# A change to a kernel

A Trainium2 kernel in Tile. Each change is traced through the code before it is run; then its result is given, and at the end why.

## The inputs

From the reference program:

~~~python
kernel_name = 'mk_adj_preln_d1_adj_256_c98efe'
def setup_inputs(seed: int = 0):
    np.random.seed(seed)
    _w = jnp.asarray
    def _rec_inputs():
        import jax
        import jax.numpy as jnp
        _gk = jax.random.key(seed)
        x = 7.22e-05 + 1 * jax.random.normal(jax.random.fold_in(_gk, 1), (32, 512, 256), jnp.float32)
        _w = (1.0 + jnp.arange(512, dtype=jnp.float32)) ** -0.5
        _w = _w / _w.mean()
        _pij = jnp.clip(0.0625 * _w[:, None] * _w[None, :], 0.0, 1.0)
        _a = jax.random.uniform(jax.random.fold_in(_gk, 2), (32, 512, 512)) < _pij
        _a = jnp.logical_or(_a, jnp.swapaxes(_a, -1, -2))
        _a = jnp.logical_or(_a, jnp.eye(512, dtype=bool))
        _af = _a.astype(jnp.float32)
        adj = _af
        return x, adj
    x, adj = _rec_inputs()
    def _L0_gnn_setup():
        import jax, jax.numpy as jnp
        import numpy as np
        from jax import lax
        DIM = 256
        EPS = 1e-05
        def _bn(h, g, b, m, v):
            scale = g / jnp.sqrt(v + EPS)
            return h * scale[None, :, None] + (b - m * scale)[None, :, None]
        def _conv1d(h, w, pad):
            return lax.conv_general_dilated(h, w, window_strides=(1,), padding=[(pad, pad)], dimension_numbers=('NCH', 'OIH', 'NCH'))
        key = jax.random.key(seed)
        ks = jax.random.split(key, 16)
        bs, n, d = (16, 2048, DIM)
        s = 0.05
        return {'x': jax.random.normal(ks[0], (bs, n, d), jnp.float32), 'mask': jnp.ones((bs, n, n), jnp.float32), 'w_se': jax.random.normal(ks[1], (3, d), jnp.float32) * s, 'b_se': jnp.zeros((3,), jnp.float32), 'conv1_w': jax.random.normal(ks[2], (d, d, 1), jnp.float32) * s, 'bn1_g': jnp.ones((d,), jnp.float32), 'bn1_b': jnp.zeros((d,), jnp.float32), 'bn1_m': jnp.zeros((d,), jnp.float32), 'bn1_v': jnp.ones((d,), jnp.float32), 'conv2_w': jax.random.normal(ks[3], (d, d, 17), jnp.float32) * s, 'bn2_g': jnp.ones((d,), jnp.float32), 'bn2_b': jnp.zeros((d,), jnp.float32), 'bn2_m': jnp.zeros((d,), jnp.float32), 'bn2_v': jnp.ones((d,), jnp.float32), 'w_msg': jax.random.normal(ks[4], (d, d), jnp.float32) * s, 'b_msg': jnp.zeros((d,), jnp.float32), 'w_ih': jax.random.normal(ks[5], (3 * d, 2 * d), jnp.float32) * s, 'b_ih': jnp.zeros((3 * d,), jnp.float32), 'w_hh': jax.random.normal(ks[6], (3 * d, d), jnp.float32) * s, 'b_hh': jnp.zeros((3 * d,), jnp.float32)}
    _L0_gnn_all = _L0_gnn_setup()
    _L0_gnn_in = {k: v for k, v in _L0_gnn_all.items() if k in ('w_se', 'b_se', 'conv1_w', 'bn1_g', 'bn1_b', 'bn1_m', 'bn1_v', 'conv2_w', 'bn2_g', 'bn2_b', 'bn2_m', 'bn2_v', 'w_msg', 'b_msg', 'w_ih', 'b_ih', 'w_hh', 'b_hh', )}
    del _L0_gnn_all
    return {
        "x": x,
        "adj": adj,
        "L0_gnn_w_se": _L0_gnn_in["w_se"],
        "L0_gnn_b_se": _L0_gnn_in["b_se"],
        "L0_gnn_conv1_w": _L0_gnn_in["conv1_w"],
        "L0_gnn_bn1_g": _L0_gnn_in["bn1_g"],
        "L0_gnn_bn1_b": _L0_gnn_in["bn1_b"],
        "L0_gnn_bn1_m": _L0_gnn_in["bn1_m"],
        "L0_gnn_bn1_v": _L0_gnn_in["bn1_v"],
        "L0_gnn_conv2_w": _L0_gnn_in["conv2_w"],
        "L0_gnn_bn2_g": _L0_gnn_in["bn2_g"],
        "L0_gnn_bn2_b": _L0_gnn_in["bn2_b"],
        "L0_gnn_bn2_m": _L0_gnn_in["bn2_m"],
        "L0_gnn_bn2_v": _L0_gnn_in["bn2_v"],
        "L0_gnn_w_msg": _L0_gnn_in["w_msg"],
        "L0_gnn_b_msg": _L0_gnn_in["b_msg"],
        "L0_gnn_w_ih": _L0_gnn_in["w_ih"],
        "L0_gnn_b_ih": _L0_gnn_in["b_ih"],
        "L0_gnn_w_hh": _L0_gnn_in["w_hh"],
        "L0_gnn_b_hh": _L0_gnn_in["b_hh"],
    }
~~~

## The kernel

This version passes the check below. Parts that the changes do not touch are left out, as marked.

~~~python
from contextlib import ExitStack
import concourse.bass as bass
import concourse.tile as tile
from concourse import mybir
from concourse.masks import make_identity
from concourse._compat import with_exitstack
F32 = mybir.dt.float32
AF = mybir.ActivationFunctionType
ALU = mybir.AluOpType
PSUM = bass.MemoryType.PSUM
P = 128
EPS = 1e-5
# ... lines 13 to 24 left out
from itertools import islice
G = 4
U = 29
Q = 18
STARTS = (0, 116, 252, 388, 523, 658, 793, 928)
NG = len(STARTS) - 1
UG = max(j - i for i, j in zip(STARTS, STARTS[1:]))
PER = (STARTS[-1] - STARTS[1]) / (NG - 1) / U
# ... lines 33 to 38 stand in the diff
def kernel_body(
    ctx: ExitStack,
    tc: tile.TileContext,
    x: bass.AP,
    adj: bass.AP,
# ... lines 44 to 50 left out
    w_ih: bass.AP,
    w_hh: bass.AP,
    out: bass.AP,
):
    nc = tc.nc
    B, N, D = x.shape
    NT = N // P
    ND = D // P
# ... lines 59 to 62 left out
    const = ctx.enter_context(tc.tile_pool(name="const", bufs=1))
    front = ctx.enter_context(tc.tile_pool(name="front", bufs=2))
    cv = ctx.enter_context(tc.tile_pool(name="cv", bufs=1))
    dram = ctx.enter_context(tc.tile_pool(name="dram", bufs=1, space=bass.MemoryType.DRAM))
    acc = ctx.enter_context(tc.tile_pool(name="acc", bufs=3, space=PSUM))
# ... lines 68 to 71 left out
    late = None
    now = 5.0
    LAG = 0.6
# ... lines 75 to 91 left out
    def matmul(ps, lhsT, rhs, **more):
        nonlocal now
        now += max(0.223, 0.005 + elements(ps) / 600.0)
        nc.tensor.matmul(ps, lhsT, rhs, **more)
# ... lines 96 to 100 left out
        for _ in range(n):
# ... lines 102 to 108 left out
    def later(t, f):
        LATER.append((t, f))
        LATER.sort(key=lambda e: e[0])
    def settle():
        while LATER:
            LATER.pop(0)[1]()
# ... lines 115 to 125 left out
    XS, HT, HB, HR, HR_AT, HG, XN, XR = {}, {}, {}, {}, {}, {}, {}, {}
# ... lines 127 to 133 left out
    def fetch(b, xs=None):
        XS[b] = front.tile([P, NT, D], F32, name="x_sb", bufs=2) if xs is None else xs
        step = NT // 2 if b == 0 else NT
# ... lines 137 to 148 left out
            HR[b] = front.tile([P, ND, N], F32, name="hT", bufs=2)
            nc.sync.dma_start(HR[b], HD[b])
            HR_AT[b] = now + 8.0
    def load_graph(b):
        if b < B and b not in HG and begun > b:
            settle_stores()
            HG[b] = front.tile([P, ND, N], F32, name="hTg", bufs=1)
            nc.sync.dma_start(HG[b], HD[b])
    def load_gates(b):
        if b >= B or b in HB:
            return
        settle_stores()
        HB[b] = late.tile([P, ND, N], F32, name="hTb", bufs=2)
        nc.sync.dma_start(HB[b], HD[b])
        HB_AT[b] = now + 8.0
    def load_conv(b):
        if b < B and b not in XC and evacuated.get(b, 1e9) <= now:
            XC[b] = late.tile([P, ND, N], F32, name="xconv", bufs=2)
            nc.sync.dma_start(XC[b], CD[b])
            XC_AT[b] = now + 7.0
    def residual(b):
        if b not in XC or b in RES or now < max(XC_AT.get(b, 1e9), HB_AT.get(b, 1e9)):
            return
        dve.tensor_tensor(XC[b], XC[b], HB[b], op=ALU.add)
        RES[b] = 1e9
        def relu():
            act.activation(XC[b], XC[b], AF.Relu)
            RES[b] = act.free + LAG
        later(dve.free + 0.3, relu)
    def load_sums(b, d):
        if b < B and (b, d) not in XN:
# ... lines 180 to 185 stand in the diff
    nc.sync.dma_start(vec, vecs)
    w1 = const.tile([P, ND, D], F32)
    nc.sync.dma_start(w1, conv1_w)
    prep_ctx = ExitStack()
    prep = prep_ctx.enter_context(tc.tile_pool(name="prep", bufs=1))
    wraw = prep.tile([P, ND, 2, 3, 3, D], F32)
    nc.gpsimd.memset(wraw[:, :, 0, 0, 0, :], 0.0)
    wflat = wraw.rearrange("p i a b c o -> p i (a b c) o")
    wmsg = const.tile([P, ND, D + 3], F32)
    bmsg = const.tile([P, D + 3], F32)
# ... lines 196 to 199 left out
    def rsqrt(dst, var):
        n = dst.shape[-1]
        t = front.tile([P, 4], F32, name="veps")
        dve.tensor_scalar(t[:, :n], var, EPS, None, op0=ALU.add)
        nc.gpsimd.tensor_tensor(dst, t[:, :n], mhalf[:, :n], op=ALU.pow)
    def bn_affine(name):
        g, bb, m, v = (vec[:, _COL[f"{name}_{k}"] : _COL[f"{name}_{k}"] + ND] for k in "gbmv")
        sc = const.tile([P, ND], F32, name=f"{name}_scale")
        sh = const.tile([P, ND], F32, name=f"{name}_shift")
        rs = front.tile([P, ND], F32, name="bn_rs")
        rsqrt(rs, v)
        dve.tensor_tensor(sc, g, rs, op=ALU.mult)
        t = front.tile([P, ND], F32, name="bn_t")
        dve.tensor_tensor(t, m, sc, op=ALU.mult)
        dve.tensor_tensor(sh, bb, t, op=ALU.subtract)
        return sc, sh
    h1 = const.tile([P, Q * RV], F32)
    def input_of(g):
        return h1[:, : Q * sizes(g)[3]].rearrange("p (q i v) -> p q i v", q=Q, i=ND)
    def zeros(g):
        at = input_of(g)
        for b in range(B + 1):
            v = U * b - STARTS[g]
            if 0 <= v <= sizes(g)[0]:
                nc.gpsimd.memset(at[:, : Q if v == sizes(g)[0] else LEAD, :, v : v + 1], 0.0)
                if v > 0:
                    nc.gpsimd.memset(at[:, Q - 1 : Q, :, v - 1 : v], 0.0)
    zeros(0)
    class Graphs:
        def __init__(self):
            self.masks, self.asked = {}, 0
            self.aug = front.tile([P, NT, 5], F32, name="aug", bufs=1)
            self.augr = front.tile([P, NT, 4, 32], F32, name="augr", bufs=1)
            self.augl = front.tile([P, NT, 32], F32, name="augl", bufs=1)
# ... lines 234 to 236 left out
            self.left = front.tile([P, P], F32, name="left", bufs=1)
            self.right = front.tile([P, N], F32, name="right", bufs=1)
        def ask(self, more):
            for k in range(self.asked, min(self.asked + more, NT * B)):
                b, c = k // NT, k % NT
# ... lines 242 to 245 left out
                for g in range(P // 32 if b >= TURNED else 0):
                    at = c * P + 32 * g
# ... lines 248 to 253 left out
    def norm(b):
# ... lines 255 to 259 left out
        step = NT // 2 if b == 0 else NT
# ... lines 261 to 291 left out
            HT[b] = front.tile([P, ND, N], F32, name="hT", bufs=2)
        ps = bank()
# ... lines 294 to 299 left out
    def conv1(g, b, o):
        hT = HT[b] if g == 0 else HR[b]
        v0, at = U * b - STARTS[g], input_of(g)
        first, last = max(0, -v0), min(U, sizes(g)[0] - v0)
        n0 = Q * first - LEAD if first else 0
        n1 = Q * last + LEAD if last < U else N
        ps = bank()
# ... lines 307 to 311 left out
        parts = [
# ... lines 313 to 326 left out
    def fives(src, n, rv, new, again=None):
        flat = src.rearrange("p q e -> p (q e)")
        def get(k, some=n):
            return src[:, k : k + 3 * some - 2 : 3, :]
        def sub(dst, a, b):
            some = n if a < 3 else n - 1
            dve.tensor_tensor(dst[:, :some, :], get(a, some), get(b, some), op=ALU.subtract)
            if a > 2:
                at = [src[:, 3 * n - 3 + b, :], flat[:, (b - 3) * rv + 1 : (b - 2) * rv + 1]]
                dve.tensor_tensor(
                    dst[:, some, :], flat[:, (a - 3) * rv + 1 : (a - 2) * rv + 1], at[b > 2],
                    op=ALU.subtract,
                )
        def less2(dst, a, b):
            dve.scalar_tensor_tensor(dst, a, -2.0, b, op0=ALU.mult, op1=ALU.add)
        d1 = new()
        sub(d1, 3, 1)
        yield d1
        t = new()
        sub(t, 2, 0)
        yield None
        less2(t, t, d1)
        yield t
        if not again:
            t = new()
        sub(t, 4, 2)
        yield None
        less2(t, d1, t)
        yield t
        f2 = new()
        sub(f2, 3, 2)
        yield None
        t = new()
        sub(t, 2, 1)
        yield None
        less2(t, t, f2)
        yield t
        less2(f2, get(1), f2)
        yield f2
    def phases(name, n, rv, bufs):
        t = cv.tile([P, n * RV], F32, name=name, bufs=bufs)
        return t[:, : n * rv].rearrange("p (q e) -> p q e", e=rv)
    def operands(g):
        rv = sizes(g)[3]
        h = h1[:, : Q * rv].rearrange("p (q e) -> p q e", q=Q)
# ... lines 372 to 378 stand in the diff
        d02 = bass.AP(d0.tensor, d0.offset, [d0.ap[0], (1, 2), (1, rv)])
        dve.tensor_tensor(
            xd, d02, x2[:, 1:2, :].to_broadcast([P, 2, rv]), op=ALU.subtract
        )
        return xd
    WD = [dram.tile([P, 3, ND, D], F32, name=f"wd{n}") for n in range(25)]
    def taps_of(get, new, inplace):
        t = new()
        dve.scalar_tensor_tensor(t, get(1), 2.0, get(0), op0=ALU.mult, op1=ALU.add)
        dve.scalar_tensor_tensor(t, get(2), 4.0, t, op0=ALU.mult, op1=ALU.add)
        yield t
        yield get(0)
        yield get(2)
        t = new()
        dve.tensor_tensor(t, get(0), get(1), op=ALU.subtract)
        dve.tensor_tensor(t, t, get(2), op=ALU.add)
        yield t
        s = t if inplace else new()
# ... lines 397 to 403 stand in the diff
        taken += 1
        return cv.tile([P, ND, D], F32, name="w", bufs=RING)
    def weights_first():
        outer = [
            taps_of(
                lambda k, i=i: wraw[:, i, :, :, k, :],
                lambda i=i: prep.tile([P, 2, 3, D], F32, name=f"g{i}", bufs=1),
# ... lines 411 to 414 left out
        for j1 in ORDER:
            g = []
            for o in outer:
                g.append(next(o))
                yield 0.0
            inner = [
                taps_of(
                    lambda k, i=i: g[i][:, :, k, :],
                    lambda i=i: prep.tile([P, 2, D], F32, name=f"gg{i}", bufs=2),
# ... lines 424 to 477 left out
    def summed(g):
        nonlocal read
        y = None
        _, nh, nz, _ = sizes(g)
        def columns(name, **more):
            return cv.tile([P, NZ], F32, name=name, **more)[:, :nz]
        def add(dst, a, b, op=ALU.add):
            SUMS.append((sums_at, lambda: dve.tensor_tensor(dst, a, b, op=op)))
# ... lines 486 to 504 left out
        for j1 in ORDER:
# ... lines 506 to 525 left out
            add(n2, n1, n2, ALU.subtract)
            more(n1, n1, 2.0, n2, ALU.subtract)
            add(zends, zends, n1[:, None, :].to_broadcast([P, 2, nz]))
            more(z[:, 1, :], n3, 2.0, n2)
            read = summed_to + len(SUMS)
            if j1 == 3:
                def first(z=z):
                    nonlocal y
                    y = cv.tile([P, 9 * NZ], F32, name="y")[:, : 9 * nz].rearrange("p (e f n) -> p e f n", e=3, f=3)
                    for f in range(3):
                        later(dve.free + 0.1, lambda f=f: act.activation(
                            y[:, :, f], z, AF.Copy, scale=float(1 << f)
                        ))
                SUMS.append((None, first))
            elif j1 in (0, 4):
                onto(j1 // 2, z)
            else:
                for f in range(3):
                    onto(f, z, ALU.subtract if (f, j1) == (1, 2) else ALU.add)
        SUMS.append((sums_at, lambda: EVAC.extend(
            (dve.free + 0.3, y, g, b, o) for b in batches(g) for o in range(ND)
        )))
        yield
    EVAC, PARTS = [], []
    def batches(g):
# ... lines 551 to 557 stand in the diff
        v0 = U * b - STARTS[g]
        first, last = max(0, -v0), min(U, nu - v0)
        c = o * nu + v0 + first
        ys = y.rearrange("p e f (h n) -> p (e f) h n", h=2)
        if g == 0 and b < 2:
            if o == 0:
                XC[b] = late.tile([P, ND, N], F32, name="xconv", bufs=2)
            full = N // Q
            for dst, src in (
                (XC[b][:, o, : Q * full].rearrange("p (u h k) -> p k h u", h=2, k=9), ys[:, :, :, c : c + full]),
                (XC[b][:, o, Q * full :], ys[:, : N - Q * full, 0, c + full]),
            ):
                act.activation(
                    dst, src, AF.Identity, bias=bn2_sh[:, o : o + 1], scale=bn2_sc[:, o : o + 1]
                )
# ... lines 573 to 579 stand in the diff
            AF.Identity, bias=bn2_sh[:, o : o + 1], scale=bn2_sc[:, o : o + 1],
        )
        act.free += 0.7
        PARTS.append(act.free + 5.0)
        n0, n1 = Q * first, min(Q * last, N)
        later(act.free + 0.4, lambda: nc.gpsimd.dma_start(CD[b][:, o, n0:n1], part[:, : n1 - n0]))
# ... lines 586 to 593 stand in the diff
    wide = in_product = exp_waits = False
    pair = None
    freed, made, made_at, bank_at = -1, 0, 0.0, 0.0
    def all_operands():
        for g in range(NG):
            yield from operands(g)
    xs = all_operands()
    def operand_some():
        nonlocal freed
        if len(X2) >= min(at_product + 1 + AHEAD, 25 * NG) or len(X2) >= 25 * made:
# ... lines 604 to 607 left out
        if got is not None:
            X2.append(got)
            X_AT.append(dve.free + LAG)
            if len(X2) % 25 == 21:
                freed = len(X2) // 25
        return True
# ... lines 614 to 620 stand in the diff
    def convolution():
        nonlocal at_product, cps, wide, in_product, pair
        def product(ps, *terms, clear=(True, True)):
            for o in range(ND):
                pairs = [
                    (w[k][:, i, o * P : (o + 1) * P], t[:, at + i * (nu + 1) : at + i * (nu + 1) + nu])
                    for k, t, at in terms
                    for i in range(ND)
                ]
                for n, (lhsT, rhs) in enumerate(pairs):
                    matmul(
                        ps[:, o * nu : (o + 1) * nu], lhsT, rhs,
                        start=(n == 0 and clear[o]), stop=(n == len(pairs) - 1),
                        skip_group_check=True,
                    )
        done = None
        def hand():
            nonlocal done, in_product
            in_product = False
            if done is not None:
                got, done = done, None
                sums.send(got)
        for g in range(NG):
            sums = summed(g)
            next(sums)
            nu, nh, nz, rv = sizes(g)
# ... lines 647 to 652 left out
            for n in range(25):
                at_product = m = 25 * g + n
# ... lines 655 to 675 left out
                w, x2 = WS[m], X2[m]
                if g == 0:
                    ps = cps.tile([P, N], F32, name="ps_c")[:, :nz]
                    d0, d1, d2 = (x2[:, 0, :], 0), (x2[:, 1, :], 0), (x2[:, 0, :], 1)
# ... lines 680 to 683 left out
                else:
                    in_product = True
                    ps = [bank_[:, :nh] for bank_ in pair]
                    if n == LONE:
                        for k in range(2):
                            product(ps[k], (1, x2[:, 1 - k, :], k), clear=(True, False))
                    else:
                        product(ps[0], (2, x2[:, 1, :], 0), clear=(True, False))
                        act.activation(ps[1], ps[0], AF.Copy)
                        yield act.free + LAG
                        load_weights(W_BASE[m] + 1)
                        for k in range(2):
                            product(ps[k], (k, XD[m][:, k, :], 0), clear=(False, False))
                        del XD[m]
                WS[m] = X2[m] = None
                done = ps if g > 0 else [ps]
                if g > 0:
                    later(now + 0.3, hand)
                at_product = m + 1
                yield now
                if g > 0:
# ... lines 705 to 718 stand in the diff
        dve.tensor_tensor(msg[:, c, :], ps[:, :D], bmsg[:, :D], op=ALU.add)
        dve.tensor_tensor(gr.aug[:, c, :3], ps[:, D:], bmsg[:, D:], op=ALU.add)
        if c % 2:
            m = msg[:, c - 1 : c + 1, :]
            later(dve.free + 0.3, lambda: act.activation(m, m, AF.Relu))
    def factors():
        aug, augl = gr.aug, gr.augl
        sq = front.tile([P, NT, 3], F32, name="sq")
        dve.tensor_tensor(sq, aug[:, :, :3], aug[:, :, :3], op=ALU.mult)
        dve.tensor_reduce(aug[:, :, 4:5], sq, axis=mybir.AxisListType.X, op=ALU.add)
        dve.tensor_scalar(augl[:, :, :3], aug[:, :, :3], 2.0, None, op0=ALU.mult)
        dve.tensor_scalar(augl[:, :, 3:4], aug[:, :, 4:5], -1.0, None, op0=ALU.mult)
        dve.tensor_copy(
            gr.augr[:, :, :, :5], aug[:, :, None, :].to_broadcast([P, NT, 4, 5])
        )
    def factors_t():
        settle_stores()
        ps = bank()
        turn(ps[:, :P], gr.augl.rearrange("p c k -> p (c k)"))
        act.activation(gr.left, ps[:, :P], AF.Copy)
        ps = bank()
        for c in range(NT):
            turn(ps[:, c * P : (c + 1) * P], gr.augr[:, c].rearrange("p r k -> p (r k)"))
        act.activation(gr.right, ps, AF.Copy)
    def kernel_exp(at):
        nonlocal now, bank_at, exp_waits
        exp_waits = False
        if not wide:
            extra = acc.tile([P, N], F32, name="ps_acc")
# ... lines 748 to 750 left out
        for c in range(NT):
            k = slice(32 * c, 32 * c + 5)
# ... lines 753 to 759 left out
    def masked(b, at, c):
        if (b, c) not in gr.masks:
            gr.ask(NT * b + c + 1 - gr.asked)
        if b < TURNED:
            m, ps = gr.masks.pop((b, c)), bank()
            for k in range(NT):
                turn(ps[:, k * P : (k + 1) * P], m[:, k * P : (k + 1) * P])
            part = at[:, :, c * P : (c + 1) * P]
            dve.tensor_tensor(part, ps.rearrange("p (k n) -> p k n", k=NT), part, op=ALU.mult)
            later(now + 1.0, lambda: gr.ask(1))
            return
        dve.transpose(gr.right, gr.masks.pop((b, c)))
        if c > 0:
            gr.ask(1)
        dve.tensor_tensor(at[:, c, :], gr.right, at[:, c, :], op=ALU.mult)
    def gather(b, msg, at, d):
        ps = bank()
        matmul_sum(ps, [(msg[:, c, d * P : (d + 1) * P], at[:, c, :]) for c in range(NT)])
        sums = gr.right if d == 0 else at[:, 0, :]
        act.activation(sums, ps, AF.Copy)
# ... lines 780 to 782 left out
    def blocks(t, rows, o):
        for g in range(P // 32):
            at = o * P + 32 * g
            nc.sync.dma_start(
                t[32 * g : 32 * g + 32, :].rearrange("i (k j) -> i k j", j=32),
                rows[:, :, at : at + 32],
# ... lines 789 to 795 stand in the diff
        if b >= TURNED:
            yield lambda: b not in NORMS
            yield NORM_AT[b]
            xs = XS.pop(b)
            nc.gpsimd.dma_start(XD_[b].rearrange("(c p) d -> p c d", p=P), xs)
# ... lines 801 to 806 left out
            HT[b] = front.tile([P, ND, N], F32, name="hT", bufs=2)
# ... lines 808 to 815 left out
            if b + 2 < B:
                later(now + 2.0, lambda: load(b + 2))
# ... lines 818 to 838 left out
    def graph(b):
        nonlocal told, exp_waits
# ... lines 841 to 844 left out
        elif b not in HG:
# ... lines 846 to 848 left out
        for c in range(NT):
# ... lines 850 to 853 left out
        yield dve.free + LAG
        load_graph(b + 1)
        factors_t()
        yield act.free + LAG
        settle_stores()
        at = front.tile([P, NT, N], F32, name="at", bufs=1)
# ... lines 860 to 863 left out
        kernel_exp(at)
        yield act.free + 0.3
        for n in range(NT):
            masked(b, at, n)
            if n < NT - 1:
                yield dve.free - 0.2
        settle()
        yield dve.free + LAG
        for d in range(ND):
            gather(b, msg, at, d)
            if d == 0 and b >= TURNED:
# ... lines 875 to 881 stand in the diff
            nc.sync.dma_start(out[b], x[b])
        else:
            nc.sync.dma_start(out[b][:, :P], x[b][:, :P])
        load_sums(b, 0)
        load_sums(b, 1)
        if b == 0:
            yield now + 8.0
        hT = HB[b]
        x_in = []
        def cols(o, g):
            return slice(g * D + o * P, g * D + (o + 1) * P)
        def products(ps, o, g, ks, then=None, of=None, clear=True):
            sources = ((whh, 0), (wih, 0), (wih, ND))
            of = of or ks
            for k in ks:
                w, at = sources[k]
                for i in range(ND):
                    matmul(
                        ps, w[:, at + i, cols(o, g)], hT[:, i, :] if k == 0 else x_in[2 * k - 2 + i],
                        start=(clear and k == of[0] and i == 0), stop=(k == of[-1] and i == ND - 1),
                        skip_group_check=True,
                    )
                if k == ks[-1] and then is not None:
                    then()
                if k == 2 and o == ND - 1 and g == 2:
                    for d in range(ND):
# ... lines 908 to 913 stand in the diff
            )
            later(act.free + 0.3, lambda: mix_last(r, z, o, s))
        def mix_last(r, z, o, s):
            if is_last(o):
                y = XR[b, o]
                dve.tensor_tensor(z[:, s], z[:, s], r[:, s], op=ALU.mult)
                dve.transpose(r[:, s], z[:, s])
# ... lines 921 to 932 stand in the diff
            return b == B - 1 and o == ND - 1
# ... lines 934 to 940 stand in the diff
            dve.scalar_tensor_tensor(y, turned, 0.5, y, op0=ALU.mult, op1=ALU.add)
        def store(y, o, s):
            for g in range(P // 32):
                at = slice(32 * g, 32 * g + 32)
                dst = OB[b][:, s.start // 32 : s.stop // 32, o * P + 32 * g : o * P + 32 * g + 32]
                src = y[at, s].rearrange("i (k j) -> i k j", j=32)
                if is_last(o):
# ... lines 948 to 961 stand in the diff
                    ps_h[:, s], ps_h[:, s], AF.Identity, bias=bn[:, o : o + 1], scale=0.5
                )
            halves = []
            hidden_at = 0.0
            def reset_hidden():
                nonlocal hidden_at
                while halves:
                    ps, s = halves.pop(0)
                    dve.scalar_tensor_tensor(
                        ps[:, s], r[:, s], 1.0, ps[:, s], op0=ALU.add, op1=ALU.mult
                    )
                    hidden_at = dve.free + 0.3
            def reset_later(ps_h, s=slice(0, N)):
                halves.append((ps_h, s))
# ... lines 976 to 1017 stand in the diff
                reset_hidden()
                yield hidden_at
# ... lines 1020 to 1026 stand in the diff
                    matmul(
                        ps[:, s], wih[:, j, cols(o, 2)], x_in[j][:, s],
                        start=False, stop=(j == 2 * ND - 1), skip_group_check=True,
                    )
# ... lines 1031 to 1036 stand in the diff
            return False
        if EVAC if SUMS[0][0] is None else SUMS[0][0] > max(now, dve.free) + 0.1:
            return False
        sum_all(summed_to + 1)
        return True
    def norm_ahead():
# ... lines 1043 to 1046 left out
    def background():
        nonlocal turn_of
        if norm_ahead():
            return True
        near = at_product + 2
        first = [(len(WS), prepare_some), (len(X2), operand_some)]
        for n, some in sorted(first, key=lambda e: e[0]):
# ... lines 1054 to 1057 left out
        for m in range(max(25, at_product), min(len(WS), 50)):
# ... lines 1059 to 1061 left out
        for _ in range(3):
# ... lines 1063 to 1066 left out
    def fill():
        while LATER and LATER[0][0] <= now:
            LATER.pop(0)[1]()
        if EVAC:
            evacuate()
        for b in (gating, gating + 1):
            if b in HB:
# ... lines 1074 to 1079 stand in the diff
        for b in range(B):
            yield from graph(b)
    def all_begins():
        for b in range(G, B):
            yield lambda: b in XS and not rows_wait
            yield from begin(b)
    rows_wait = turning = False
    def all_rows():
        nonlocal rows_wait
        for b in range(G):
            yield from begin(b)
            yield act.free + LAG
            yield from rows(0, b)
        for g in range(1, NG):
            for b in batches(g):
                yield lambda: (
                    freed >= g - 1 and begun > b and not turning and at_product >= 25 * g - 4
# ... lines 1097 to 1101 left out
                if b + 1 in batches(g) and b + 1 < begun:
                    later(now + 2.5, lambda b=b: load_row(b + 1))
                yield HR_AT[b]
                yield from rows(g, b)
# ... lines 1106 to 1121 left out
    unused, waits = acc.tile([P, N], F32, name="ps_acc"), 0
    keep_warm(16)
    load(0)
    while 0 in NORMS:
# ... lines 1126 to 1143 left out
    for b in (2, 3):
        at = (b - 2) * NT * D
# ... lines 1146 to 1154 left out
    while streams:
        names = [k for k in streams if hold[k] is None or hold[k]()]
        able = [k for k in names if ready[k] <= now]
        if not able:
# ... lines 1159 to 1161 left out
            if waits % 4 == 3 and not HB:
# ... lines 1163 to 1186 left out
def kernel(**inputs):
# ... lines 1188 to 1192 left out
    given = {k: _np.asarray(v) for k, v in inputs.items()}
# ... lines 1194 to 1209 left out
    for name, a in sent.items():
        a = _np.ascontiguousarray(a)
        arrays[f"in_{name}_dram"] = a
        args.append(nc.dram_tensor(f"in_{name}_dram", a.shape, _mybir.dt.from_np(a.dtype), kind="ExternalInput").ap())
    shape, dtype = _OUT
    args.append(nc.dram_tensor("out_0_dram", shape, _mybir.dt.from_np(_np.dtype(dtype)), kind="ExternalOutput").ap())
# ... lines 1216 to 1219 left out
~~~

## The check

Each version is built for the chip and then run in the instruction-level simulator with its race detector on. The run must end, and the outputs must be finite and agree with the reference within bounds. A version can fail by a data race, a semaphore race, a deadlock, NaN or inf, wrong values, a read of memory that it has not written, or a refusal by the build. The simulator fills memory that was never written with NaN and refuses most reads of bytes that still belong to an earlier tile. Tile gives a tile its slot at its first write; tiles of one tag take their slots in the order in which the code first writes them, while other ready work may be reordered; a deadlock over slots is found when the kernel is built.

## Change 1, to the kernel above

~~~diff
--- before.py
+++ after.py
@@ -33,6 +33,7 @@
 TURNED = 8
 LEAD = 9
 LONE = 6
+HALF = 256
 ORDER = (3, 0, 4, 2, 1)
 GSCALE = (0.5, -0.5, -1.0 / 6.0, 1.0 / 6.0, 1.0)
 @with_exitstack
@@ -180,6 +181,7 @@
             settle_stores()
             XN[b, d] = late.tile([P, N], F32, name="xnb", bufs=2)
             nc.sync.dma_start(XN[b, d], ND_[b, d])
+            XN_AT[b] = now + 6.0
     fetch(0)
     fetch(1)
     vec = const.tile([P, _NCOL], F32)
@@ -372,7 +374,7 @@
         for x1 in fives(h, 6, rv, lambda: phases("x1", 6, rv, 2), again=True):
             yield None
             if x1 is not None:
-                yield from fives(x1, 2, rv, lambda: phases("x2", 2, rv, 7))
+                yield from fives(x1, 2, rv, lambda: phases("x2", 2, rv, 6))
     def ends(x2, rv):
         xd = phases("xd", 2, rv, 2)
         d0 = x2[:, 0, :]
@@ -397,7 +399,9 @@
         dve.scalar_tensor_tensor(s, get(1), 2.0, t, op0=ALU.mult, op1=ALU.add)
         yield s
     WS, W_AT = [], []
-    RING = 9
+    RING = 6
+    PLAIN = 7
+    FIRST_FAST = 1
     W_BASE, taken = [], 0
     def new_w():
         nonlocal taken
@@ -551,7 +555,7 @@
         return range(STARTS[g] // U, (STARTS[g + 1] - 1) // U + 1)
     def evacuate():
         t, y, g, b, o = EVAC[0]
-        if now < t or act.free > now + 0.9 or len(PARTS) > 2 and now < PARTS[-3]:
+        if now < t or act.free > now + 0.9 or len(PARTS) > 1 and now < PARTS[-2]:
             return False
         EVAC.pop(0)
         nu, nh, _, _ = sizes(g)
@@ -573,7 +577,7 @@
             if o == ND - 1:
                 evacuated[b] = XC_AT[b] = act.free + 0.7 + LAG
             return True
-        part = late.tile([P, Q * U], F32, name="part", bufs=3)[:, : Q * (last - first)]
+        part = late.tile([P, Q * U], F32, name="part", bufs=2)[:, : Q * (last - first)]
         act.activation(
             part.rearrange("p (u h k) -> p k h u", h=2, k=9),
             ys[:, :, :, c : c + last - first],
@@ -586,8 +590,8 @@
         if o == ND - 1 and last == U:
             evacuated[b] = PARTS[-1]
         return True
-    AHEAD = 4
-    HB_AT, gating = {}, 0
+    AHEAD, SOON = 3, -1
+    HB_AT, XN_AT, gating = {}, {}, 0
     XC, XC_AT, RES, evacuated = {}, {}, {}, {}
     X2, X_AT, XD = [], [], {}
     at_product = 0
@@ -614,7 +618,7 @@
     prepare, prepare_at = weights_first(), 26.0
     def prepare_some():
         nonlocal prepare_at
-        if len(WS) >= 25 or len(WS) >= at_product + 5 or now < prepare_at:
+        if len(WS) >= 25 or len(WS) >= at_product + 3 or now < prepare_at:
             return False
         prepare_at = next(prepare)
         return True
@@ -705,14 +709,53 @@
                     yield lambda: done is None
             hand()
     def late_pools():
-        nonlocal late, wih, whh
+        nonlocal late, wih, whh, wsum, tsum
         prep_ctx.close()
         late = ctx.enter_context(tc.tile_pool(name="late", bufs=1))
         whh = late.tile([P, ND, 3 * D], F32, name="whh")
         wih = late.tile([P, 2 * ND, 3 * D], F32, name="wih")
         nc.sync.dma_start(whh, w_hh)
         nc.sync.dma_start(wih, w_ih)
-    wih = whh = None
+        wsum = late.tile([P, 2, 3, D], F32, name="wsum")
+        tsum = [
+            [late.tile([P, n, HALF], F32, name=f"t{k}_{j}") for j, n in enumerate((2, 1, 1))]
+            for k in range(2)
+        ]
+    wih = whh = wsum = tsum = None
+    def weight_sums():
+        for k, w in enumerate((whh, wih)):
+            a11, a12 = w[:, 0, :D], w[:, 1, :D]
+            a21, a22 = w[:, 0, D : 2 * D], w[:, 1, D : 2 * D]
+            s1, s2, s4 = (wsum[:, k, j, :] for j in range(3))
+            dve.tensor_tensor(s1, a21, a22, op=ALU.add)
+            dve.tensor_tensor(s2, s1, a11, op=ALU.subtract)
+            dve.tensor_tensor(s4, a12, s2, op=ALU.subtract)
+            dve.tensor_tensor(a21, a11, a21, op=ALU.subtract)
+    OPEN, NEW, NEW_DONE, NEW_B, MIXED = 0, [], [], [FIRST_FAST], [0, 0]
+    UPDATED = [0, 0]
+    T_AT, T_STEP = {}, {}
+    sums_free = [FIRST_FAST, FIRST_FAST]
+    def data_sums(b):
+        step = T_STEP.get(b, 0)
+        if step == 6 or b >= B - PLAIN or sums_free[step > 3] != b:
+            return
+        n, k = divmod(step, 2)
+        if (RES if k else HB_AT).get(b, 1e9) > now:
+            return
+        t = XC[b] if k else HB[b]
+        t13, t2, t4 = tsum[k]
+        if n == 0:
+            dve.tensor_tensor(
+                t13, t[:, :, HALF:], t[:, 0, :].rearrange("p (h n) -> p h n", h=2),
+                op=ALU.subtract,
+            )
+        elif n == 1:
+            dve.tensor_tensor(t2[:, 0], t[:, 1, HALF:], t13[:, 0], op=ALU.subtract)
+        else:
+            dve.tensor_tensor(t4[:, 0], t[:, 1, :HALF], t2[:, 0], op=ALU.subtract)
+        T_STEP[b] = step + 1
+        if k == 1:
+            T_AT[b, n] = dve.free + 0.3
     def messages(b, msg, c):
         ps = bank()[:, : D + 3]
         matmul_sum(ps, [(HG[b][:, i, c * P : (c + 1) * P], wmsg[:, i, :]) for i in range(ND)])
@@ -789,7 +832,7 @@
             )
     def load_res(b, o):
         if (b, o) not in XR:
-            XR[b, o] = late.tile([P, Q * U], F32, name="part", bufs=3)[:, :N]
+            XR[b, o] = late.tile([P, Q * U], F32, name="part", bufs=2)[:, :N]
             blocks(XR[b, o], XB[b], o)
     def begin(b):
         nonlocal begun, turning
@@ -875,7 +918,7 @@
                 gr.ask(1)
             yield now
     def gates(b):
-        nonlocal gating
+        nonlocal gating, OPEN
         load_gates(b)
         gating = b
         if b < B - 1:
@@ -908,6 +951,7 @@
                         later(now + 2.0, lambda d=d: load_sums(b + 1, d))
                 yield now
         def mix_next(r, ps_n, z, o, s):
+            MIXED[0] += 1
             act.activation(
                 r[:, s], ps_n[:, s], AF.Tanh,
                 bias=vec[:, _COL["b_ih"] + 2 * ND + o : _COL["b_ih"] + 2 * ND + o + 1],
@@ -921,12 +965,14 @@
                 dve.tensor_tensor(y[:, s], r[:, s], y[:, s], op=ALU.add)
                 later(dve.free + 0.4, lambda: store(y, o, s))
                 return
-            t = late.tile([P, N], F32, name="o_sb", bufs=2)
+            t = late.tile([P, N], F32, name="o_sb", bufs=1)
             dve.tensor_tensor(t, hT[:, o, :], r, op=ALU.subtract)
             dve.scalar_tensor_tensor(t, z, 1.0, t, op0=ALU.add, op1=ALU.mult)
             dve.scalar_tensor_tensor(r, t, 0.5, r, op0=ALU.mult, op1=ALU.add)
             later(dve.free, lambda: leave(r, t, o))
         def leave(r, t, o):
+            nonlocal OPEN
+            OPEN -= 1
             dve.transpose(t, r)
             later(dve.free + 0.4, lambda: store(t, o, slice(0, N)))
         def is_last(o):
@@ -934,7 +980,7 @@
         def mix_ahead(z, o):
             load_res(b, o)
             y = XR[b, o]
-            zh, turned = (late.tile([P, Q * U], F32, name="part", bufs=3)[:, :N] for _ in range(2))
+            zh, turned = (late.tile([P, Q * U], F32, name="part", bufs=2)[:, :N] for _ in range(2))
             dve.scalar_tensor_tensor(zh, z, 1.0, hT[:, o, :], op0=ALU.add, op1=ALU.mult)
             dve.tensor_scalar(z, z, -0.5, 0.5, op0=ALU.mult, op1=ALU.add)
             dve.transpose(turned, zh)
@@ -948,14 +994,39 @@
                     (nc.scalar if g % 2 else nc.sync).dma_start(dst, src)
                 else:
                     nc.gpsimd.dma_start(dst, src, accum_op=ALU.add)
-        for o in range(ND):
+        fast = FIRST_FAST <= b < B - PLAIN
+        if b == B - PLAIN:
+            for w, at in ((whh, w_hh), (wih, w_ih)):
+                nc.sync.dma_start(w[:, 0, D : 2 * D], at[:, 0, D : 2 * D])
+        def some_new(n):
+            if not NEW:
+                return
+            yield now
+            hidden, at, then, last = NEW_DONE[0]
+            hidden()
+            yield at()
+            while NEW and n > 0:
+                NEW.pop(0)()
+                n -= 1
+                if last and len(NEW) == 2:
+                    for d in range(ND):
+                        later(now + 0.5, lambda d=d: load_sums(NEW_B[0] + 1, d))
+                if not NEW:
+                    NEW_DONE.pop()
+                    then()
+                    if last:
+                        NEW_B[0] += 1
+                yield now
+        def unit(o):
             r = z = None
             def reset():
                 nonlocal r
-                settle()
                 if is_last(o):
                     load_res(b, o)
-                r = late.tile([P, N], F32, name="r", bufs=2)
+                if not fast:
+                    if OPEN > 1:
+                        settle()
+                    r = late.tile([P, N], F32, name="r", bufs=2)
                 act.activation(r, ps_r, AF.Tanh, bias=brz[:, o : o + 1], scale=0.5)
             def hidden_half(ps_h, s=slice(0, N)):
                 act.activation(
@@ -976,42 +1047,175 @@
                 later(act.free + 0.3, reset_hidden)
             def update():
                 nonlocal z
+                UPDATED[0] += 1
+                if OPEN > 0:
+                    settle()
                 z = late.tile([P, N], F32, name="z")
                 act.activation(
                     z, ps_z, AF.Tanh, bias=brz[:, ND + o : ND + o + 1], scale=0.5
                 )
             def mix(ps_n, s=slice(0, N)):
+                nonlocal OPEN
+                OPEN += 1
+                MIXED[1] += not fast
                 later(now + 0.3, lambda r=r, z=z, o=o: mix_next(r, ps_n, z, o, s))
-            ps_r = acc.tile([P, N], F32, name="ps_acc")
-            ps_h = None
-            yield from products(ps_r, o, 0, (0,), of=(0, 2))
-            if o == 0:
-                ps_h = acc.tile([P, N], F32, name="ps_acc")
-                yield from products(ps_h, o, 2, (0,), lambda: hidden_half(ps_h))
-                yield lambda: RES.get(b, 1e9) < 1e9
-                yield RES[b]
-                x_in.extend([XC[b][:, i, :] for i in range(ND)] + [XN[b, d] for d in range(ND)])
-            yield from products(ps_r, o, 0, (1, 2), reset, (0, 2))
-            if ps_h is None and not is_last(o):
-                ps_h = acc.tile([P, N], F32, name="ps_acc")
-                yield from products(ps_h, o, 2, (0,), lambda: hidden_half(ps_h))
-            if ps_h is not None:
+            if fast:
+                if o == 0:
+                    if b == FIRST_FAST:
+                        weight_sums()
+                    if RES.get(b, 1e9) > now:
+                        yield from some_new(4)
+                        yield lambda: RES.get(b, 1e9) < 1e9
+                        yield RES[b]
+                    x_in.extend([XC[b][:, i, :] for i in range(ND)] + [XN[b, d] for d in range(ND)])
+                lo, hi = slice(0, HALF), slice(HALF, N)
+                sources = ((whh, hT), (wih, XC[b]))
+                def term(ps, weight, data, begin=False, end=False):
+                    for k, (w, t) in enumerate(sources):
+                        matmul(
+                            ps, weight(k, w), data(k, t),
+                            start=(begin and k == 0), stop=(end and k == 1), skip_group_check=True,
+                        )
+                def given(i, g):
+                    return lambda k, w: w[:, i, cols(o, g)]
+                def summed_w(j):
+                    return lambda k, w: wsum[:, k, j, o * P : (o + 1) * P]
+                def part_of(i, s):
+                    return lambda k, t: t[:, i, s]
+                def summed_t(j):
+                    at, n = ((0, 0), (0, 1), (1, 0), (2, 0))[j]
+                    return lambda k, t: tsum[k][at][:, n]
+                def hidden(ps, i):
+                    matmul(
+                        ps, whh[:, i, cols(o, 2)], hT[:, i, :],
+                        start=(i == 0), stop=(i == ND - 1), skip_group_check=True,
+                    )
+                    if i == ND - 1:
+                        hidden_half(ps)
+                    yield now
+                def spread(ps, k):
+                    if dve.free < now + SOON:
+                        yield max(now, fifth_at)
+                        dve.tensor_tensor(ps[:, hi], ps_z[:, lo], fifth, op=ALU.add)
+                        return dve.free + 0.3
+                    yield now
+                    act.activation(ps[:, hi], ps_z[:, lo], AF.Copy)
+                    owed.add(k)
+                    return act.free + LAG
+                def settle_owed(ps, k, then):
+                    if k not in owed:
+                        then()
+                        return
+                    dve.tensor_tensor(ps[:, hi], ps[:, hi], fifth, op=ALU.add)
+                    later(dve.free + 0.2, then)
+                ps_r = acc.tile([P, N], F32, name="ps_acc")
+                term(ps_r[:, lo], given(0, 0), part_of(0, lo), begin=True)
+                if UPDATED[0] < UPDATED[1]:
+                    yield now + 0.5
+                    if UPDATED[0] < UPDATED[1]:
+                        settle()
+                ps_z = acc.tile([P, N], F32, name="ps_acc")
+                act.activation(ps_z[:, lo], ps_r[:, lo], AF.Copy)
+                copy_at = act.free + LAG
+                yield now
+                yield from some_new(4 if o == 0 else 2)
+                if o == 0:
+                    yield lambda: (b, 1) in T_AT
+                    yield T_AT[b, 1]
+                yield copy_at
+                term(ps_r[:, hi], summed_w(0), summed_t(0))
+                term(ps_r[:, lo], given(1, 0), part_of(1, lo))
+                term(ps_z[:, lo], summed_w(1), summed_t(2))
+                if OPEN > 1:
+                    settle()
+                r = late.tile([P, N], F32, name="r", bufs=2)
+                fifth = r[:, lo]
+                act.activation(fifth, ps_r[:, hi], AF.Copy)
+                fifth_at = act.free + 0.3
+                owed = set()
+                r_at = yield from spread(ps_r, 0)
+                ps_h = None
+                if o == 0 and MIXED[0] == MIXED[1]:
+                    ps_h = acc.tile([P, N], F32, name="ps_acc")
+                    yield from hidden(ps_h, 0)
+                    yield from hidden(ps_h, 1)
+                yield from some_new(4)
+                yield r_at
+                term(ps_z[:, lo], given(0, 1), summed_t(1))
+                if o == ND - 1:
+                    sums_free[0] = b + 1
+                z_at = yield from spread(ps_z, 1)
+                term(ps_r[:, hi], summed_w(2), part_of(1, hi))
+                yield XN_AT[b]
+                yield from products(ps_r, o, 0, (2,), lambda: settle_owed(ps_r, 0, reset), clear=False)
+                if ps_h is None:
+                    if MIXED[0] < MIXED[1]:
+                        yield now + 0.5
+                        if MIXED[0] < MIXED[1]:
+                            settle()
+                    ps_h = acc.tile([P, N], F32, name="ps_acc")
+                    yield from hidden(ps_h, 0)
+                    yield from hidden(ps_h, 1)
                 reset_later(ps_h)
-            else:
-                parts = []
-                for s in (slice(0, N - P), slice(N - P, N)):
-                    ps = acc.tile([P, N], F32, name="ps_acc")
-                    parts.append((ps, s))
-                    for i in range(ND):
-                        matmul(
-                            ps[:, s], whh[:, i, cols(o, 2)], hT[:, i, s],
-                            start=(i == 0), stop=(i == ND - 1), skip_group_check=True,
-                        )
-                    hidden_half(ps, s)
-                    reset_later(ps, s)
-                    yield now
-            ps_z = acc.tile([P, N], F32, name="ps_acc")
-            yield from products(ps_z, o, 1, (0, 1, 2), update)
+                if o == 0:
+                    yield lambda: (b, 2) in T_AT
+                    yield T_AT[b, 2]
+                yield z_at
+                term(ps_z[:, lo], given(1, 1), summed_t(3))
+                if o == ND - 1:
+                    sums_free[1] = b + 1
+                yield now
+                UPDATED[1] += 1
+                yield from products(ps_z, o, 1, (2,), lambda: settle_owed(ps_z, 1, update), clear=False)
+                if o == 0:
+                    load_gates(b + 1)
+                def new(k, i, end, ps_h=ps_h, o=o):
+                    matmul(
+                        ps_h, wih[:, k * ND + i, cols(o, 2)], x_in[2 * k + i],
+                        start=False, stop=end, skip_group_check=True,
+                    )
+                order = (0, 1) if o == 0 else (1, 0)
+                NEW.extend(
+                    (lambda k=k, i=i, n=n: new(k, i, n == 3))
+                    for n, (k, i) in enumerate((k, i) for k in order for i in range(ND))
+                )
+                NEW_DONE.append((reset_hidden, lambda: hidden_at, lambda ps_h=ps_h: mix(ps_h), o == ND - 1))
+                MIXED[1] += 1
+                return
+            elif NEW:
+                yield from some_new(4)
+            if not fast:
+                ps_r = acc.tile([P, N], F32, name="ps_acc")
+                ps_h = None
+                yield from products(ps_r, o, 0, (0,), of=(0, 2))
+                if o == 0:
+                    ps_h = acc.tile([P, N], F32, name="ps_acc")
+                    yield from products(ps_h, o, 2, (0,), lambda: hidden_half(ps_h))
+                    yield lambda: RES.get(b, 1e9) < 1e9
+                    yield RES[b]
+                    x_in.extend([XC[b][:, i, :] for i in range(ND)] + [XN[b, d] for d in range(ND)])
+                yield from products(ps_r, o, 0, (1, 2), reset, (0, 2))
+                if ps_h is None and not is_last(o):
+                    ps_h = acc.tile([P, N], F32, name="ps_acc")
+                    yield from products(ps_h, o, 2, (0,), lambda: hidden_half(ps_h))
+                if ps_h is not None:
+                    reset_later(ps_h)
+                else:
+                    parts = []
+                    for s in (slice(0, N - P), slice(N - P, N)):
+                        ps = acc.tile([P, N], F32, name="ps_acc")
+                        parts.append((ps, s))
+                        for i in range(ND):
+                            matmul(
+                                ps[:, s], whh[:, i, cols(o, 2)], hT[:, i, s],
+                                start=(i == 0), stop=(i == ND - 1), skip_group_check=True,
+                            )
+                        hidden_half(ps, s)
+                        reset_later(ps, s)
+                        yield now
+                ps_z = acc.tile([P, N], F32, name="ps_acc")
+                UPDATED[1] += 1
+                yield from products(ps_z, o, 1, (0, 1, 2), update)
             if o == 0:
                 load_gates(b + 1)
             if not is_last(o):
@@ -1020,7 +1224,7 @@
                 yield from products(
                     ps_h, o, 2, (1, 2) if o == 0 else (2, 1), lambda: mix(ps_h), clear=False
                 )
-                continue
+                return
             later(act.free + 0.2, lambda: mix_ahead(z, o))
             for ps, s in parts:
                 for j in range(2 * ND):
@@ -1031,6 +1235,8 @@
                 mix(ps, s)
                 yield now
             settle()
+        for o in range(ND):
+            yield from unit(o)
     turn_of = 0
     def sum_some():
         if not SUMS:
@@ -1074,6 +1280,7 @@
                 load_conv(b)
                 if dve.free < now + 1.5:
                     residual(b)
+                    data_sums(b)
         while dve.free < now + 1.5 and background():
             pass
     def all_graphs():
~~~

### Trace

1. Hunks in order.
- `HALF = 256`; `XN_AT` records a time for each `xnb` load.
- Tag "x2" goes from 7 to 6 slots, `RING` ("w") from 9 to 6, with `PLAIN = 7`, `FIRST_FAST = 1`.
- `evacuate` holds back by `PARTS[-2]` instead of `PARTS[-3]`; tag "part" goes from 3 to 2 slots in `evacuate`, `load_res` and `mix_ahead`.
- `AHEAD` 4 to 3, `SOON = -1`, `prepare_some` lead 5 to 3.
- `late_pools` adds `wsum` [P,2,3,256] and the `tsum` tiles; new `weight_sums` and `data_sums`.
- "o_sb" goes from 2 slots to 1, with the counters `OPEN`, `MIXED`, `UPDATED`.
- `gates` gets `fast` units for b = 1..24, `some_new`, and a reload of the `a21` blocks at b = 25. `fill` calls `data_sums`.

2. Is the seven-product algebra right? Take a as gate by i, and b as i by column half. `weight_sums`: s1 = a21+a22, s2 = s1-a11, s4 = a12-s2, and a21 becomes a11-a21 = s3. `data_sums`: `t13[:,0]` = b12-b11, `t13[:,1]` = b22-b12, t2 = b22-t1, t4 = b21-t2. `ps_r[lo]` = a11·b11, copied to `ps_z[lo]`; `ps_r[hi]` = s1·t1 = p5; `ps_r[lo]` += a12·b21 gives c11. `ps_z[lo]` += s2·t2 gives u2; `ps_r[hi]` = u2+p5, then += s4·b22 gives c12. `ps_z[lo]` += s3·t3 gives u3; `ps_z[hi]` = u3+p5 gives c22; `ps_z[lo]` += a22·t4 gives c21. The algebra holds.

3. Do the written bits support `ps_z`, which never gets `start=True`? Its copied halves must be added to. The Trainium skill's PSUM page says that ScalarE and VectorE writes leave the bits alone, so the previous user of the bank decides. Batch 0 runs plain, and its `ps_r`, `ps_h` and `ps_z` each cover all 512 columns. A fast `ps_r` clears its bank with the first `lo` matmul, then sets `lo` and `hi`; a fast `ps_h` covers N. Every printed gates user therefore leaves 512 set columns. The bodies of `keep_warm`, `bank` and the rest of `kernel_exp` are left out. Nothing printed breaks the bits.

4. Are the new operands legal? `dve.tensor_tensor(ps[:, hi], ps_z[:, lo], fifth, ...)` has one PSUM input and one SBUF input, fp32 out. `settle_owed` likewise. `data_sums` reads SBUF only. `wsum` is written by `weight_sums` at b = 1, o = 0, before the first `summed_w`. The `tsum` tiles are written before use because of `(b, 1) in T_AT` and `(b, 2) in T_AT`; t3 comes with t1 in step n = 0.

5. Are the weights plain again for b = 25? The DMA reloads `w[:, 0, D : 2 * D]` of both tiles, exactly the `a21` blocks. It is written after all the fast r and z matmuls; pending `NEW` matmuls read `cols(o, 2)` only, which are other columns. This closes by the column ranges.

6. Does `fifth` survive? `fifth = r[:, lo]`, and `reset` writes the same `r` with `act.activation(r, ps_r, AF.Tanh, ...)` when `fast`, since only `not fast` makes a new tile. Case k = 0: the addition is written before `reset`, good. Case k = 1 on the VectorE branch: `fifth` is read in `spread(ps_z, 1)`, before `reset`, good. Case k = 1 on the ScalarE branch (`dve.free >= now - 1`): the addition waits for `settle_owed(ps_z, 1, update)`, after `products(ps_z, ...)`. If 0 was not owed, `reset` ran directly at the end of `products(ps_r, ...)`, so `ps_z[hi]` receives a tanh value instead of p5. If 0 was owed, `reset` sits in `LATER` and may run either before or after. The values of the timing model are not printed in full, so which units take this path is not certain, but `fill` keeps VectorE busy ahead of `now`, which makes it likely. That would be a finite wrong z gate.

7. "x2" with 6 slots: `AHEAD = 3` allows output index at most at_product+3. Five allocations serve five outputs, the fourth and fifth swapped. Output 8 is allocation 9, the fourth that needs a freed slot; the limit needs at_product >= 5, so product 4 is already written. No cycle. "w" with 6 slots: three tiles per product at most on the printed branch; `load_weights` is left out.

8. "o_sb" with one slot: `mix_last` writes t, and `leave` transposes into it and stores later. `update` calls `settle()` when `OPEN > 0`, and `reset` or the fast path when `OPEN > 1`. A second t written before the first one's `store` would block, but `LATER` is sorted by time and `leave` is put in at `dve.free`, well ahead of the next unit's mix. Nothing printed forces the overlap.

9. "part" with two slots. In `evacuate` one part lives until its DMA, and two can be outstanding. Now the last unit, b = B-1 = 31, o = 1, which is plain (31 >= 25). `reset` calls `load_res(31, 1)`: `XR[31, 1]` is a "part" tile, first written by the DMAs of `blocks`. Next, `later(act.free + 0.2, lambda: mix_ahead(z, o))` runs, at the latest in the closing `settle()`. In it `zh, turned = (late.tile([P, Q * U], F32, name="part", bufs=2)[:, :N] for _ in range(2))` makes two more of that tag.

10. First writes in code order: y = `XR[31, 1]` (DMA), zh (`scalar_tensor_tensor(zh, z, 1.0, hT...)`), turned (`dve.transpose(turned, zh)`). With two slots, say y takes slot 0 and zh slot 1. The transpose needs a slot for `turned`. Slot 1 is freed only after zh's last reader, which is this same transpose. Slot 0 is freed only after y's last access, but `dve.scalar_tensor_tensor(y, turned, 0.5, y, ...)` reads `turned`, and `mix_last` and `store` use y after that. Both releases depend on the instruction that waits for the slot.

11. Can anything break this cycle? The second `load_res` in `mix_ahead` does nothing, since the key exists. The tag and pool are the same in all three calls, and the size is no issue. Three slots held exactly these three tiles before; two cannot. Reordering does not help, because all three tiles are live at the transpose on any order. `is_last` is true for (31, 1) whatever the timing model does.

12. Space: added are `wsum` 6144 B and `tsum` 8192 B per partition. Freed are three w tiles at 6144 B, a part at 2088 B, an o_sb at 2048 B and one x2 (about 2.2 KB). Net growth is about 1.9 KB, and the total cannot be formed from the printed lines.

13. Weighing: the three live "part" tiles in two slots are certain on every schedule and would be met while the kernel is built. The overwritten `fifth` would give wrong values only once the simulator ran. The forecast is a slot deadlock at the transpose into `turned`.

Verdict before the run: it deadlocks (chance of passing: 3 in 100).

### Result

The version deadlocked.

~~~text
DeadlockException: Deadlock detected!
Tile xnb_4002 (needed by I-4003, InstDMACopy from kernel.py::183) is waiting for a slot of tag 'xnb' (without tag= or offset=, a tile's tag is its name) of pool 'late' (bufs=2); all of that tag's slots are held by xnb_3537, xnb_3539.
If the tiles on a line above must be live at the same time, raise bufs= for their tag or give some of them another tag.
  line 1423, in kernel: with _tile.TileContext(nc) as tc:
~~~

## Trying a fix

The message: xnb_4002 waits for one of two slots held by xnb_3537 and xnb_3539, evidently one batch's pair. A fast `gates(b)` ends with its last unit's four products still in `NEW`; two read `XN[b, d]`. The next `gates` runs `load_sums(b, 0)` before `some_new` writes them, so that DMA waits for readers written behind it. The change's deferral through `NEW` sets this off. A repair must load only once the two products in `NEW` that read the old pair are written, and fetch `x_in` after that; raising the slots would cost space. The queued load can also fix its batch number when queued, as a guard, since `NEW_B` moves. Mended too: the three live "part" tiles of steps 9 and 10, the overwritten `fifth` of step 6, and a delayed `reset` that `reset_hidden` may overtake.

~~~diff
--- before.py
+++ after.py
@@ -926,6 +926,7 @@
         else:
             nc.sync.dma_start(out[b][:, :P], x[b][:, :P])
-        load_sums(b, 0)
-        load_sums(b, 1)
+        if not NEW:
+            load_sums(b, 0)
+            load_sums(b, 1)
         if b == 0:
             yield now + 8.0
@@ -981,5 +982,5 @@
             load_res(b, o)
             y = XR[b, o]
-            zh, turned = (late.tile([P, Q * U], F32, name="part", bufs=2)[:, :N] for _ in range(2))
+            zh, turned = (t[0].rearrange("p h n -> p (h n)") for t in tsum)
             dve.scalar_tensor_tensor(zh, z, 1.0, hT[:, o, :], op0=ALU.add, op1=ALU.mult)
             dve.tensor_scalar(z, z, -0.5, 0.5, op0=ALU.mult, op1=ALU.add)
@@ -1011,5 +1012,5 @@
                 if last and len(NEW) == 2:
                     for d in range(ND):
-                        later(now + 0.5, lambda d=d: load_sums(NEW_B[0] + 1, d))
+                        later(now + 0.5, lambda d=d, n=NEW_B[0] + 1: load_sums(n, d))
                 if not NEW:
                     NEW_DONE.pop()
@@ -1068,5 +1069,4 @@
                         yield lambda: RES.get(b, 1e9) < 1e9
                         yield RES[b]
-                    x_in.extend([XC[b][:, i, :] for i in range(ND)] + [XN[b, d] for d in range(ND)])
                 lo, hi = slice(0, HALF), slice(HALF, N)
                 sources = ((whh, hT), (wih, XC[b]))
@@ -1108,5 +1108,5 @@
                         return
                     dve.tensor_tensor(ps[:, hi], ps[:, hi], fifth, op=ALU.add)
-                    later(dve.free + 0.2, then)
+                    then()
                 ps_r = acc.tile([P, N], F32, name="ps_acc")
                 term(ps_r[:, lo], given(0, 0), part_of(0, lo), begin=True)
@@ -1147,5 +1147,12 @@
                 z_at = yield from spread(ps_z, 1)
                 term(ps_r[:, hi], summed_w(2), part_of(1, hi))
+                if o == 0:
+                    for d in range(ND):
+                        load_sums(b, d)
+                    x_in.extend([XC[b][:, i, :] for i in range(ND)] + [XN[b, d] for d in range(ND)])
                 yield XN_AT[b]
+                if 1 in owed:
+                    dve.tensor_tensor(ps_z[:, hi], ps_z[:, hi], fifth, op=ALU.add)
+                    owed.discard(1)
                 yield from products(ps_r, o, 0, (2,), lambda: settle_owed(ps_r, 0, reset), clear=False)
                 if ps_h is None:
@@ -1194,4 +1201,6 @@
                     yield lambda: RES.get(b, 1e9) < 1e9
                     yield RES[b]
+                    for d in range(ND):
+                        load_sums(b, d)
                     x_in.extend([XC[b][:, i, :] for i in range(ND)] + [XN[b, d] for d in range(ND)])
                 yield from products(ps_r, o, 0, (1, 2), reset, (0, 2))
~~~

Every xnb load now comes after the last products of the pair it replaces, and every use of `XN` comes after its load. `mix_ahead` takes the two idle [P, 2, 256] `tsum` tiles, so no byte is added and only `XR` holds a "part". The owed addition to `ps_z` precedes the write over `fifth`. The risk left is in "ps_acc", "z" and "o_sb", whose write order rests on the timing model's left-out lines and shifts slightly with the direct `reset` and `update`. Chance of passing: 66 in 100.

The patched version passed the check.

The run confirms that the build completes and the values agree, in the simulator and not on a chip. The patch cures the load order; the "part", `fifth` and direct-call hunks were not tested alone. It gives up the late addition into `ps_z`, so later products there wait for it. The forecast's "only `XR` holds a "part"" is false: `evacuate` makes such tiles too. That `reset_hidden` may overtake `reset` was a guess at the left-out timing model.

## Why change 1 failed

A tile takes its slot at its first write, and tiles of one tag are first written in code order, as the check states. The slot is freed only after the last use of the tile that holds it. A load written before such a use is safe only where neither that use nor the work it needs waits for the load; written after the last use, it cannot close such a cycle. Here the loads of the next pair stood before two queued products that read the old pair. The other waits that close the cycle can be followed only in part, since lines are left out. Before the change each product was issued inside its unit, and the next loads came after `k == 2` of the last one, so the loads at the top of `gates` were harmless.

On a chip. The build stops while the instructions are being ordered, so no program exists and nothing reaches a chip.

The trace in hindsight. The verdict of a deadlock was right, but the trace reached it through tag "part", whereas the message reports `xnb`. Step 13 is false in "a slot deadlock at the transpose into `turned`": the build stopped at a DMA into `xnb`. Step 3 is false in "Every printed gates user therefore leaves 512 set columns": in the last unit of batch 31 each `ps` of `parts` covers only `ps[:, s]`, which is 384 or 128 columns. No fast unit comes after it, so this does no harm. No step followed `XN` through `NEW`, although step 1 listed `some_new`; step 4 checked `wsum` and `tsum` but not `x_in`.

Steps 9 to 11 count correctly: y, zh and turned are three live "part" tiles in two slots. The patched version moves zh and turned into the idle `tsum` tiles, and adds `fifth` to `ps_z` before `reset` writes over it, which answers step 6. No run shows either fault by itself. Steps 3 and 12 rested partly on left-out lines; the patched version passed with both as they were.

To carry over. When products are deferred across a batch boundary, list every tile their queued lambdas read, and check each load of the same tag that must take one of those slots, including loads left at the top of the next batch. Issuing it after the last queued product that reads the old tile is enough; the rest of the queue may remain, as with the loads queued at `len(NEW) == 2`.
